# A change to a kernel

A Trainium2 kernel in raw Bass. Each change is traced through the code before it is run; then its result is given, and at the end why.

## The inputs

From the reference program:

~~~python
kernel_name = 'mk_gnn_ffn_d1_gnn_r32_990c88'
~~~

The reference program's inputs, by name, type and shape:

~~~text
x: float32 [3125, 256]
src: int32 [50000]
dst: int32 [50000]
L0_gnn_Wq: float32 [256, 256]
L0_gnn_bq: float32 [256]
L0_gnn_Wk: float32 [256, 256]
L0_gnn_bk: float32 [256]
L0_gnn_Wv: float32 [256, 256]
L0_gnn_bv: float32 [256]
L0_gnn_Wo: float32 [256, 256]
L0_gnn_bo: float32 [256]
L0_gnn_W1: float32 [256, 512]
L0_gnn_b1: float32 [512]
L0_gnn_W2: float32 [512, 256]
L0_gnn_b2: float32 [256]
L0_gnn_bn1_g: float32 [256]
L0_gnn_bn1_b: float32 [256]
L0_gnn_bn2_g: float32 [256]
L0_gnn_bn2_b: float32 [256]
L0_ffn_router_w1: float32 [256, 128]
L0_ffn_router_b1: float32 [128]
L0_ffn_router_w2: float32 [128, 6]
L0_ffn_router_b2: float32 [6]
L0_ffn_expert_w1: float32 [6, 256, 256]
L0_ffn_expert_b1: float32 [6, 256]
L0_ffn_expert_w2: float32 [6, 256, 256]
L0_ffn_expert_b2: float32 [6, 256]
L0_ffn_expert_w3: float32 [6, 256, 256]
L0_ffn_expert_b3: float32 [6, 256]
~~~

## The kernel

This version passes the check below. Parts that the changes do not touch are left out, as marked.

~~~python
from contextlib import ExitStack
import concourse.bass as bass
from concourse import mybir
F32 = mybir.dt.float32
BF16 = mybir.dt.bfloat16
I32 = mybir.dt.int32
ALU = mybir.AluOpType
ACT = mybir.ActivationFunctionType
X = mybir.AxisListType.X
P = 128
N = 3125
D = 256
DC = D // P
HEADS = 8
HD = D // HEADS
E = 50000
NT = -(-N // P)
NTAIL = N - (NT - 1) * P
ET = -(-E // P)
ETAIL = E - (ET - 1) * P
SB = 16
BATCHES = -(-(ET + NT - 1) // SB)
STEPS = BATCHES * SB
TC = 98
TCH = -(-ET // TC)
TB = 4
ROW = D + HEADS
HOME = ROW + HEADS
AGG = HOME
G = 4
NG = SB // G
PARTS = 3
RING = 3
BANKS = 3
BIG = 1e30
FAR = 65536.0
EPS = 1e-5
NEG_SLOPE = 0.2
NC = 448
NCH = -(-N // NC)
NCT = N - (NCH - 1) * NC
FF = 512
FC = FF // P
NEXP = 6
RH = 128
S = 2 * P
ETILES = (2 * N + NEXP * (S - 1)) // S
SLOTC = ETILES * S // P
EMAX = -(-N // S)
WEXP = 2 * DC * D + 2 * DC
def bcast(ap, shape):
    return ap.to_broadcast(shape)
def in_pairs(eng, n, body, peel=1):
    for j in range(min(2 * peel, n)):
        body(j, j % 2)
    if n // 2 > peel:
        with eng.Fori(peel, n // 2) as i:
            body(i * 2, 0)
            body(i * 2 + 1, 1)
    if n % 2 and n > 2 * peel:
        body(n - 1, 0)
class Alloc:
    def __init__(self, nc, ctx, phase):
        self.nc, self.ctx, self.phase = nc, ctx, phase
    def sb(self, name, shape, dt=F32):
        return self.ctx.enter_context(self.nc.sbuf_tensor(f"{self.phase}_{name}", shape, dt))
    def ps(self, name, shape, dt=F32):
        return self.ctx.enter_context(self.nc.psum_tensor(f"{self.phase}_{name}", shape, dt))
    def sem(self, name):
        return self.ctx.enter_context(self.nc.semaphore(f"{self.phase}_{name}"))
def apart(eng, passed):
    eng.sem_inc(passed, 1)
class Chain:
    def __init__(self, eng, sem):
        self.eng, self.sem, self.n = eng, sem, 0
    def link(self, ins):
        self.mark(ins)
        self.join()
    def mark(self, ins):
        ins.then_inc(self.sem, 1)
        self.n = self.n + 1
    def join(self):
        self.eng.wait_ge(self.sem, self.n)
# ... lines 84 to 107 left out
    def _(sp):
        def store_row(j, k):
            sp.wait_ge(row_ready, j + 1)
            sp.dma_start(io["table"][bass.ds(j * P, P), :], qkv[:, k, 2 * D:]).then_inc(row_out[k], 16)
        in_pairs(sp, NT, store_row)
        sp.wait_ge(row_out[0], 16 * ((NT + 1) // 2))
        sp.wait_ge(row_out[1], 16 * (NT // 2))
    @block.gpsimd
    def _(pool):
        def keep_xnT(j, k):
            pool.wait_ge(xnT_ready, j + 1)
            apart(pool, go)
            nc.gpsimd.tensor_copy(xnT[:, :, bass.ds(j * P, P)],
                                  xnT_ring[:, k, :].rearrange("p (c n) -> p c n", c=DC)).then_inc(xnT_kept, 1)
        in_pairs(pool, NT, keep_xnT)
    @block.scalar
    def _(act):
        def normalize(j, k):
            if not isinstance(j, int) or j >= 2:
                act.wait_ge(xnT_done, j - 1)
                apart(act, act_passed)
            row = bass.ds(j, 1)
            nc.scalar.activation(xn[:, k, :], xN[:, row, :].rearrange("p a d -> p (a d)"), ACT.Identity,
                                 bias=offset[:, row], scale=rstd[:, row]).then_inc(xn_ready, 1)
        def evacuate(j, k):
            act.wait_ge(xnT_done, j + 1)
            if not isinstance(j, int) or j >= 2:
                act.wait_ge(xnT_kept, j - 1)
                act.wait_ge(qkv_done, j - 1)
            nc.scalar.copy(xnT_ring[:, k, :], psT[k][:, 0:D]).then_inc(xnT_ready, 1)
        def keep_s(j, k):
            act.wait_ge(row_ready, j + 1)
            apart(act, act_passed)
            nc.scalar.copy(sTab[:, bass.ds(j, 1), :].rearrange("p a h -> p (a h)"), qkv[:, k, 3 * D:]).then_inc(s_kept, 1)
        def step(j, k):
            evacuate(j, k)
            normalize(j + 2, k)
            keep_s(j - 2, k)
# ... lines 146 to 168 left out
        def heads(j, k):
            c.n = base + 2 * j
            dve.wait_ge(qkv_done, j + 1)
            if not isinstance(j, int) or j >= 2:
                dve.wait_ge(row_out[k], (j - k) * 8)
                dve.wait_ge(s_kept, j - 1)
            c.link(nc.vector.tensor_tensor(qkv[:, k, 0:3 * D], psQKV[k][:, 0:3 * D], bias[:], ALU.add))
            c.link(nc.vector.scalar_tensor_tensor(qk[:, k, :], qkv[:, k, 0:D], float(HD) ** -0.5, qkv[:, k, D:2 * D], ALU.mult, ALU.mult))
            nc.vector.tensor_reduce(qkv[:, k, 3 * D:], qk[:, k, :].rearrange("p (h c) -> p h c", h=HEADS), X, ALU.add).then_inc(row_ready, 1)
# ... lines 178 to 180 left out
        def transpose(j, k):
            pe.wait_ge(xn_ready, j + 1)
            if not isinstance(j, int) or j >= 2:
                pe.wait_ge(xnT_ready, j - 1)
            for c in range(DC):
                last = nc.tensor.transpose(psT[k][:, c * P:(c + 1) * P], xn[:, k, c * P:(c + 1) * P], ident[:])
            last.then_inc(xnT_done, 1)
# ... lines 188 to 197 left out
        def step(j, k):
            if not isinstance(j, int) or j + 1 < NT:
                transpose(j + 1, 1 - k)
            product(j, k)
        in_pairs(pe, NT, step)
def plan_steps(nc, a, io, keep, plan, nodes, home):
# ... lines 204 to 257 left out
    LASTP = ET - 1 - (TCH - 1) * TC
# ... lines 259 to 297 left out
    def _(act):
        act.wait_ge(var_ready, 1)
        nc.scalar.activation(xstd[:], xvar[:], ACT.Sqrt).then_inc(std_ready, 1)
# ... lines 301 to 371 left out
        c.mark(nc.vector.tensor_scalar(plan["through"][:], t1[:], -1.0, BIG, ALU.add, ALU.mult))
# ... lines 373 to 390 left out
def load_dense_weights(nc, sp, sem, io, wts):
    for name, key in (("Wo", "wo"), ("W1", "w1"), ("W2", "w2"), ("router_w1", "rw1")):
        sp.dma_start(wts[key][:], io[name].rearrange("(c p) n -> p c n", p=P)).then_inc(sem, 16)
    sp.dma_start(wts["rw2"][:], io["router_w2"]).then_inc(sem, 16)
# ... lines 395 to 402 left out
def run_steps(nc, a, io, keep, plan, home, wts, vself):
    ident, sTab = keep["ident"], keep["sTab"]
    rows = [a.sb(f"rows{i}", [P, SB, AGG]) for i in range(RING)]
    away = a.sb("away", [P, 2, G, P], BF16)
    hot16 = a.sb("hot16", [P, RING, NG, G, P], BF16)
    hotT = a.sb("hotT", [P, 2, G, P], BF16)
    sParts = a.sb("s_parts", [P, NT + 1, PARTS, HEADS], BF16)
# ... lines 410 to 417 left out
    ends = a.sb("ends", [P, 2, SB])
    ahead = [a.sb(f"ahead{i}", [HEADS, SB + 1]) for i in range(RING)]
    behind = a.sb("behind", [HEADS, SB + 1])
    join = a.sb("join_max", [HEADS, 2, SB])
# ... lines 422 to 431 left out
    change = a.sb("change", [1, HEADS])
    ident16 = a.sb("ident16", [P, P], BF16)
    dst = plan["dst"]
    early = vself[:].rearrange("p j d -> p (j d)")
    dstB = early[:, 0:2 * TB * P].rearrange("p (k b s h) -> p k b s h", k=2, b=TB, h=HEADS)
    dstTs, differs = (early[:, n * 2 * TB * P:(n + 1) * 2 * TB * P].rearrange("p (k b e) -> p k b e", k=2, b=TB) for n in (1, 2))
    psHot = [a.ps(f"psHot{i}", [P, G, P], BF16) for i in range(2)]
    psD = a.ps("psD", [P, SB, PARTS * HEADS])
    psHome = [a.ps(f"psHome{i}", [P, 512]) for i in range(BANKS)]
    psJoin = a.ps("psJoin", [P, 512])
    psS = psJoin[:, 0:P]
    psM = psS.rearrange("p (s h) -> p s h", h=HEADS)
    psEnds = psJoin[0:HEADS, 128:128 + 2 * SB].rearrange("p (q s) -> p q s", q=2)
    psOuter = psJoin[:, 192:192 + 2 * SB].rearrange("p (q s) -> p q s", q=2)
    psWas = psJoin[0:1, 256:256 + HEADS]
    psRatio = psJoin[:, 320:320 + HEADS]
    psExp = a.ps("psExp", [P, SB, HEADS])
    psDT = [psHome[i][:].rearrange("p (b e) -> p b e", e=P) for i in range(2)]
    dstB_ready = a.sem("dstB_ready")
    dT_done = a.sem("dT_done")
    dT_copied = a.sem("dT_copied")
    differs_ready = a.sem("differs_ready")
    edge_ready = a.sem("edge_ready")
    gathered = [[a.sem(f"gathered{i}_{g}") for g in range(NG)] for i in range(RING)]
    weights_in = a.sem("weights_in")
    start = a.sem("start")
    away_ready = a.sem("away_ready")
    home_hot_ready = a.sem("home_hot_ready")
    hot_ready = a.sem("hot_ready")
    hotT_done = a.sem("hotT_done")
    hotT_ready = a.sem("hotT_ready")
    sd_done = a.sem("sd_done")
    sd_ready = a.sem("sd_ready")
    ss_ready = a.sem("ss_ready")
    ssT_done = a.sem("ssT_done")
    ssT_ready = a.sem("ssT_ready")
    ends_ready = a.sem("ends_ready")
    ends_done = a.sem("ends_done")
    join_ready = a.sem("join_ready")
    outer_done = a.sem("outer_done")
    runT_ready = a.sem("runT_ready")
    run_done = a.sem("run_done")
    arg_ready = a.sem("arg_ready")
    exp_ready = a.sem("exp_ready")
    was_ready = a.sem("was_ready")
    ratio_ready = a.sem("ratio_ready")
    change_ready = a.sem("change_ready")
    change_done = a.sem("change_done")
    rescaled = a.sem("rescaled")
    msg_ready = a.sem("msg_ready")
    home_done = a.sem("home_done")
    home_added = a.sem("home_added")
    chain = a.sem("dve_chain")
    act_passed = a.sem("act_passed")
    block = a.ctx.enter_context(nc.Block())
    def past(b, first=1):
        return not isinstance(b, int) or b >= first
    def more(b, n):
        return not isinstance(b, int) or b + n < BATCHES
    def in_rounds(eng, body):
        for b in range(BATCHES):
            body(b, b % RING, b // RING)
    def windows(engine, b, g):
        _, w = nc.values_load_multi_w_load_instructions(
            plan["windowI"][0:1, bass.ds(b * SB + g * G, G)], engines=[engine], min_val=0, max_val=NT,
            skip_runtime_bounds_check_because="a step minus its tile is a window")
        return w
    @block.gpsimd
    def _(pool):
        for b in range(BATCHES):
            for s in range(SB):
                if b >= RING and s % G == 0:
                    pool.wait_ge(home_done, (b - RING) * SB + s + G)
                pool.indirect_dma_start(rows[b % RING][:, s, 0:ROW], None, io["table"],
                                        bass.IndirectOffsetOnAxis(plan["srcI"][:, b * SB + s:b * SB + s + 1], 0)).then_inc(gathered[b % RING][s // G], 16)
    @block.sync
    def _(sp):
        load_dense_weights(nc, sp, weights_in, io, wts)
        sp.wait_ge(start, 3)
        sp.dma_start(vself[:], io["table"].rearrange("(j p) n -> p j n", p=P)[:, :, 0:D]).then_inc(weights_in, 16)
        sp.wait_ge(weights_in, 16 * (15 + 2 * NEXP))
    groups = [range(b, min(b + TB, BATCHES)) for b in range(0, BATCHES, TB)]
    def spread_heads(g):
        k, n = g % 2, len(groups[g])
        cols = dst[:, groups[g][0] * SB:(groups[g][-1] + 1) * SB].rearrange("p (b s) -> p b s", s=SB)
        nc.scalar.copy(dstB[:, k, 0:n, :, :], bcast(cols.unsqueeze(3), [P, n, SB, HEADS])).then_inc(dstB_ready, 1)
    def run_edges(act):
        spread_heads(0)
        spread_heads(1)
        for g, members in enumerate(groups):
            k, n = g % 2, len(members)
            act.wait_ge(dT_done, g + 1)
            if g >= 2:
                act.wait_ge(differs_ready, g - 1)
            nc.scalar.copy(dstTs[:, k, 0:n, :], psDT[k][:, 0:n, :]).then_inc(dT_copied, 1)
            if g + 2 < len(groups):
                spread_heads(g + 2)
            act.wait_ge(differs_ready, g + 1)
            nc.scalar.activation(plan["edgeBack"][:, members[0]:members[-1] + 1, P - 1:0:-1], differs[:, k, 0:n, 0:P - 1],
                                 ACT.Copy, scale=-BIG).then_inc(edge_ready, 1)
    @block.scalar
    def _(act):
        def make_hot(x, k, g):
            if past(x, RING):
                act.wait_ge(hotT_done, x * NG - RING * NG + g + 1)
            apart(act, act_passed)
            for s in range(G):
                last = nc.scalar.activation(away[:, g % 2, s, :], plan["iota"][:], ACT.Abs, bias=plan["negRel"][:, bass.ds(x * SB + g * G + s, 1)])
            last.then_inc(away_ready, 1)
            act.wait_ge(away_ready, x * NG + g + 1)
            nc.scalar.activation(hot16[:, k, g, :, :], away[:, g % 2, :, :], ACT.Relu, bias=1.0, scale=-1.0).then_inc(hot_ready, 1)
        def copy_scores(x, k, r):
            for g in range(NG):
                act.wait_ge(gathered[k][g], r * (16 * G) + 16 * G)
            if past(x):
                act.wait_ge(arg_ready, x)
            nc.scalar.copy(ss[:], rows[k][:, :, D:ROW]).then_inc(ss_ready, 1)
        def copy_scores_T(x):
            act.wait_ge(ssT_done, x + 1)
            nc.scalar.copy(ssT[:], psS).then_inc(ssT_ready, 1)
        def copy_hot(x, g):
            act.wait_ge(hotT_done, x * NG + g + 1)
            if past(x) or g >= 2:
                act.wait_ge(sd_done, x * NG + g - 1)
            nc.scalar.copy(hotT[:, g % 2, :, :], psHot[g % 2][:]).then_inc(hotT_ready, 1)
        def exponent(x, k):
            act.wait_ge(was_ready, x + 1)
            nc.scalar.activation(ratio[:], wasr[:], ACT.Exp).then_inc(ratio_ready, 1)
            act.wait_ge(arg_ready, x + 1)
            nc.scalar.activation(psExp[:], ar[:], ACT.Exp).then_inc(exp_ready, 1)
            nc.scalar.activation(rows[k][:, :, D:ROW], ar[:], ACT.Exp).then_inc(exp_ready, 1)
        def home_hot(b, k, g):
            if past(b) or g >= 2:
                act.wait_ge(home_done, b * SB + g * G - G)
            act.wait_ge(hot_ready, b * NG + g + 1)
            nc.scalar.copy(hotHome[:, g % 2, :, :], hot16[:, k, g, :, :]).then_inc(home_hot_ready, 1)
        def batch(b, k, r):
            x, kx = b + 1, (k + 1) % RING
            home_hot(b, k, 1)
            if more(b, 1):
                copy_hot(x, 0)
                copy_hot(x, 1)
            home_hot(b, k, 2)
            if more(b, 1):
                copy_scores(x, kx, r + (k + 1) // RING)
                copy_scores_T(x)
            if more(b, 2):
                make_hot(b + 2, (k + 2) % RING, 0)
            if more(b, 1):
                copy_hot(x, 2)
                copy_hot(x, 3)
            home_hot(b, k, 3)
            if more(b, 2):
                make_hot(b + 2, (k + 2) % RING, 1)
            if more(b, 1):
                exponent(x, kx)
                home_hot(x, kx, 0)
            if more(b, 2):
                make_hot(b + 2, (k + 2) % RING, 2)
                make_hot(b + 2, (k + 2) % RING, 3)
        run_edges(act)
        for g in range(NG):
            make_hot(0, 0, g)
        for g in range(NG):
            copy_hot(0, g)
        copy_scores(0, 0, 0)
        copy_scores_T(0)
        make_hot(1, 1, 0)
        make_hot(1, 1, 1)
        exponent(0, 0)
        home_hot(0, 0, 0)
        make_hot(1, 1, 2)
        make_hot(1, 1, 3)
        in_rounds(act, batch)
    LINKS = 15
    @block.vector
    def _(dve):
        c = Chain(dve, chain)
        nc.vector.tensor_copy(ident16[:], ident[:]).then_inc(start, 1)
        c.link(nc.vector.tensor_copy(sParts[:, :, 0, :], sTab[:]))
        c.link(nc.vector.tensor_tensor(sRest[:], sTab[:], sParts[:, :, 0, :], ALU.subtract))
        c.link(nc.vector.tensor_copy(sParts[:, :, 1, :], sRest[:]))
        c.link(nc.vector.tensor_tensor(sRest[:], sRest[:], sParts[:, :, 1, :], ALU.subtract))
        nc.vector.tensor_copy(sParts[:, :, 2, :], sRest[:]).then_inc(start, 1)
        c.mark(nc.vector.memset(ahead[RING - 1][:, SB:SB + 1], -BIG))
        c.mark(nc.vector.memset(behind[:, SB:SB + 1], -BIG))
        for g, members in enumerate(groups):
            k, n = g % 2, len(members)
            dve.wait_ge(dT_copied, g + 1)
            if g >= 2:
                dve.wait_ge(edge_ready, g - 1)
                c.join()
            nc.vector.tensor_tensor(differs[:, k, 0:n, 0:P - 1], dstTs[:, k, 0:n, 1:P], dstTs[:, k, 0:n, 0:P - 1], ALU.not_equal).then_inc(differs_ready, 1)
            dve.wait_ge(differs_ready, g + 1)
            c.mark(nc.vector.tensor_scalar(plan["edge"][:, members[0]:members[-1] + 1, 1:P], differs[:, k, 0:n, 0:P - 1], -BIG, None, ALU.mult))
        dve.wait_ge(edge_ready, len(groups))
        c.join()
        apart(dve, start)
        base = c.n
        def add_home(b, k, s, w):
            n = b * SB + s
            dve.wait_ge(home_done, n + 1)
            if s:
                dve.wait_ge(home_added, n)
            else:
                dve.wait_ge(rescaled, b * 2 + 2)
            h = home[:, bass.ds(w, 1), :].rearrange("p a d -> p (a d)")
            nc.vector.tensor_tensor(h, h, psHome[(k * SB + s) % BANKS][:, 0:HOME], ALU.add).then_inc(home_added, 1)
        def local_maxima(x):
            c.n = base + x * LINKS
            dve.wait_ge(ssT_ready, x + 1)
            c.link(nc.vector.tensor_tensor_scan(fwd[:], edges_of(x), ssT[:], -BIG, ALU.add, ALU.max))
            c.link(nc.vector.tensor_tensor_scan(local[:, ::-1], back_of(x), fwd[:, ::-1], -BIG, ALU.add, ALU.max))
            nc.vector.tensor_tensor(ends[:], bcast(plan["ofStep"][:].unsqueeze(1), [P, 2, SB]),
                                    bcast(local[:, ::P - 1].unsqueeze(2), [P, 2, SB]), ALU.mult).then_inc(ends_ready, 1)
        def edges_of(x):
            return plan["edge"][:, bass.ds(x, 1), :].rearrange("p a e -> p (a e)")
        def back_of(x):
            return plan["edgeBack"][:, bass.ds(x, 1), :].rearrange("p a e -> p (a e)")
        def join_steps(x, k):
            c.n = base + x * LINKS + 2
            t = bass.ds(x * SB, SB)
            f = ahead[k]
            dve.wait_ge(ends_done, x + 1)
            c.link(nc.vector.tensor_copy(f[:, 0:1], ahead[(k + RING - 1) % RING][:, SB:SB + 1]))
            c.mark(nc.vector.tensor_tensor_scan(f[:, 1:SB + 1], plan["through"][:, t], psEnds[:, 1, :], f[:, 0:1], ALU.add, ALU.max))
            c.link(nc.vector.tensor_tensor_scan(behind[:, SB - 1::-1], plan["throughBack"][:, bass.ds(x, 1), :].rearrange("h a s -> h (a s)"),
                                                psEnds[:, 0, ::-1], -BIG, ALU.add, ALU.max))
            nc.vector.tensor_tensor(join[:, 0, :], f[:, 0:SB], plan["linked"][:, t], ALU.add).then_inc(join_ready, 1)
            nc.vector.tensor_tensor(join[:, 1, :], behind[:, 1:SB + 1], plan["linked"][:, bass.ds(x * SB + 1, SB)], ALU.add).then_inc(join_ready, 1)
        def run_maxima(x):
            c.n = base + x * LINKS + 5
            dve.wait_ge(outer_done, x + 1)
            c.link(nc.vector.tensor_tensor(picked[:], psOuter, bcast(plan["ofStep"][:].unsqueeze(1), [P, 2, SB]), ALU.mult))
            c.link(nc.vector.tensor_reduce(outer[:], picked[:], X, ALU.add))
            c.link(nc.vector.tensor_tensor_scan(fwd[:], edges_of(x), local[:], outer[:, 0:1], ALU.add, ALU.max))
            if past(x):
                dve.wait_ge(run_done, x)
            nc.vector.tensor_tensor_scan(runT[:, ::-1], back_of(x), fwd[:, ::-1], outer[:, 1:2], ALU.add, ALU.max).then_inc(runT_ready, 1)
        def dst_scores(x):
            dve.wait_ge(sd_done, x * NG + NG)
            nc.vector.tensor_reduce(sd[:], psD[:].rearrange("p s (t h) -> p s h t", t=PARTS), X, ALU.add).then_inc(sd_ready, 1)
        def edge_scores(x):
            c.n = base + x * LINKS + 8
            dve.wait_ge(sd_ready, x + 1)
            dve.wait_ge(ss_ready, x + 1)
            if past(x):
                dve.wait_ge(exp_ready, x * 2)
            c.mark(nc.vector.tensor_tensor(at[:], ss[:], sd[:], ALU.add))
            dve.wait_ge(run_done, x + 1)
            c.mark(nc.vector.tensor_tensor(am[:], psM, sd[:], ALU.add))
            c.mark(nc.vector.tensor_tensor(was[:], psWas, sd[0:1, 0, :], ALU.add))
        def leaky_scores(x, k):
            c.n = base + x * LINKS + 11
            c.join()
            c.mark(nc.vector.scalar_tensor_tensor(al[:], at[:], NEG_SLOPE, at[:], ALU.mult, ALU.max))
            c.mark(nc.vector.scalar_tensor_tensor(am[:], am[:], NEG_SLOPE, am[:], ALU.mult, ALU.max))
            c.mark(nc.vector.scalar_tensor_tensor(wasl[:], was[:], NEG_SLOPE, was[:], ALU.mult, ALU.max))
            last = bcast(plan["isLast"][:, bass.ds(x * SB, SB)].unsqueeze(2), [P, SB, HEADS])
            c.mark(nc.vector.tensor_tensor(rows[k][:, :, ROW:AGG], psM, last, ALU.mult))
        def exponents(x):
            c.n = base + x * LINKS + 15
            c.join()
            if past(x):
                dve.wait_ge(ratio_ready, x)
            nc.vector.tensor_tensor(wasr[:], wasl[:], am[0:1, 0, :], ALU.subtract).then_inc(was_ready, 1)
            nc.vector.tensor_tensor(ar[:], al[:], am[:], ALU.subtract).then_inc(arg_ready, 1)
        def messages(b, k, g):
            if g == 0:
                dve.wait_ge(exp_ready, b * 2 + 1)
            v = rows[k][:, g * G:g * G + G, 0:D].rearrange("p s (h c) -> p s h c", h=HEADS)
            ex = bcast(psExp[:, g * G:g * G + G, :].unsqueeze(3), [P, G, HEADS, HD])
            nc.vector.tensor_tensor(v, v, ex, ALU.mult).then_inc(msg_ready, 1)
        def changes(x):
            dve.wait_ge(ratio_ready, x + 1)
            if past(x):
                dve.wait_ge(change_done, x)
            nc.vector.scalar_tensor_tensor(change[:], ratio[:], -1.0, bcast(plan["link"][0:1, bass.ds(x * SB, 1)], [1, HEADS]),
                                           ALU.add, ALU.mult).then_inc(change_ready, 1)
        def rescale(b, w):
            dve.wait_ge(change_done, b + 1)
            if past(b):
                dve.wait_ge(home_added, b * SB)
            h = home[:, bass.ds(w, 1), :].rearrange("p a d -> p (a d)")
            v = h[:, 0:D].rearrange("p (h c) -> p h c", h=HEADS)
            nc.vector.scalar_tensor_tensor(v, bcast(psRatio.unsqueeze(2), [P, HEADS, HD]), 1.0, v, ALU.add, ALU.mult).then_inc(rescaled, 1)
            nc.vector.scalar_tensor_tensor(h[:, D:ROW], psRatio, 1.0, h[:, D:ROW], ALU.add, ALU.mult).then_inc(rescaled, 1)
        def batch(b, k, r):
            x, kx = b + 1, (k + 1) % RING
            w = windows(mybir.EngineType.DVE, b, 0)
            rescale(b, w[0])
            add_home(b, k, 0, w[0])
            messages(b, k, 1)
            add_home(b, k, 1, w[1])
            add_home(b, k, 2, w[2])
            add_home(b, k, 3, w[3])
            if more(b, 1):
                local_maxima(x)
            w = windows(mybir.EngineType.DVE, b, 1)
            add_home(b, k, 4, w[0])
            messages(b, k, 2)
            add_home(b, k, 5, w[1])
            if more(b, 1):
                join_steps(x, kx)
            add_home(b, k, 6, w[2])
            w2 = windows(mybir.EngineType.DVE, b, 2)
            add_home(b, k, 7, w[3])
            if more(b, 1):
                run_maxima(x)
            add_home(b, k, 8, w2[0])
            messages(b, k, 3)
            add_home(b, k, 9, w2[1])
            if more(b, 1):
                dst_scores(x)
            add_home(b, k, 10, w2[2])
            if more(b, 1):
                edge_scores(x)
            add_home(b, k, 11, w2[3])
            if more(b, 1):
                leaky_scores(x, kx)
            w = windows(mybir.EngineType.DVE, b, 3)
            add_home(b, k, 12, w[0])
            if more(b, 1):
                exponents(x)
            add_home(b, k, 13, w[1])
            if more(b, 1):
                changes(x)
                messages(x, kx, 0)
            add_home(b, k, 14, w[2])
            add_home(b, k, 15, w[3])
        local_maxima(0)
        join_steps(0, 0)
        dst_scores(0)
        run_maxima(0)
        edge_scores(0)
        leaky_scores(0, 0)
        exponents(0)
        assert c.n == base + LINKS
        messages(0, 0, 0)
        changes(0)
        in_rounds(dve, batch)
    @block.tensor
    def _(pe):
        def transpose_scores(x):
            pe.wait_ge(ss_ready, x + 1)
            if past(x):
                pe.wait_ge(arg_ready, x)
            nc.tensor.transpose(psS, ss[:].rearrange("p s h -> p (s h)"), ident[:]).then_inc(ssT_done, 1)
        def transpose_hot(x, k, g):
            pe.wait_ge(hot_ready, x * NG + g + 1)
            if past(x) or g >= 2:
                pe.wait_ge(hotT_ready, x * NG + g - 1)
            for s in range(G):
                last = nc.tensor.transpose(psHot[g % 2][:, s, :], hot16[:, k, g, s, :], ident16[:])
            last.then_inc(hotT_done, 1)
        def look_up(x, g):
            w = windows(mybir.EngineType.PE, x, g)
            pe.wait_ge(hotT_ready, x * NG + g + 1)
            if g == 0 and past(x):
                pe.wait_ge(sd_ready, x)
            for s in range(g * G, g * G + G):
                last = nc.tensor.matmul(psD[:, s, :], hotT[:, g % 2, s % G, :],
                                        sParts[:, bass.ds(w[s % G], 1), :, :].rearrange("p a t h -> p (a t h)"), start=True, stop=True)
            last.then_inc(sd_done, 1)
        def step_ends(x):
            pe.wait_ge(ends_ready, x + 1)
            if past(x):
                pe.wait_ge(rescaled, x * 2)
            nc.tensor.matmul(psEnds, plan["ofHead"][:], ends[:], start=True, stop=True).then_inc(ends_done, 1)
        def step_outer(x):
            pe.wait_ge(join_ready, x * 2 + 2)
            nc.tensor.matmul(psOuter, plan["toHead"][:], join[:], start=True, stop=True)
            nc.tensor.matmul(psWas, join[:, 0, 0:1], ident[0:HEADS, 0:HEADS], start=True, stop=True).then_inc(outer_done, 1)
        def transpose_back(x):
            pe.wait_ge(runT_ready, x + 1)
            nc.tensor.transpose(psS, runT[:], ident[:]).then_inc(run_done, 1)
        def spread_change(x):
            pe.wait_ge(change_ready, x + 1)
            pe.wait_ge(home_hot_ready, x * NG + 1)
            nc.tensor.matmul(psRatio, hotHome[0:1, 0, 0, :], change[:], start=True, stop=True).then_inc(change_done, 1)
        def sum_steps(b, k, first, last):
            if first % G == 0:
                pe.wait_ge(exp_ready, b * 2 + 2)
                pe.wait_ge(msg_ready, b * NG + first // G + 1)
                pe.wait_ge(home_hot_ready, b * NG + first // G + 1)
            for s in range(first, last):
                n = b * SB + s
                if past(b) or s >= BANKS:
                    pe.wait_ge(home_added, n + 1 - BANKS)
                nc.tensor.matmul(psHome[(k * SB + s) % BANKS][:, 0:HOME], hotHome[:, s // G % 2, s % G, :], rows[k][:, s, :],
                                 start=True, stop=True).then_inc(home_done, 1)
        def batch(b, k, r):
            x, kx = b + 1, (k + 1) % RING
            if not more(b, 1):
                for g in range(NG):
                    sum_steps(b, k, g * G, g * G + G)
                return
            sum_steps(b, k, 0, 2)
            transpose_hot(x, kx, 0)
            transpose_hot(x, kx, 1)
            sum_steps(b, k, 2, 4)
            transpose_scores(x)
            look_up(x, 0)
            sum_steps(b, k, 4, 6)
            step_ends(x)
            look_up(x, 1)
            sum_steps(b, k, 6, 8)
            step_outer(x)
            transpose_hot(x, kx, 2)
            transpose_hot(x, kx, 3)
            sum_steps(b, k, 8, 9)
            look_up(x, 2)
            look_up(x, 3)
            sum_steps(b, k, 9, 10)
            transpose_back(x)
            sum_steps(b, k, 10, 12)
            sum_steps(b, k, 12, 16)
            spread_change(x)
        pe.wait_ge(start, 2)
        for g, members in enumerate(groups):
            pe.wait_ge(dstB_ready, g + 1)
            if g >= 2:
                pe.wait_ge(dT_copied, g - 1)
            for i in range(len(members)):
                last = nc.tensor.transpose(psDT[g % 2][:, i, :], dstB[:, g % 2, i, :, :].rearrange("p s h -> p (s h)"), ident[:])
            last.then_inc(dT_done, 1)
        pe.wait_ge(dT_copied, len(groups))
        transpose_hot(0, 0, 0)
        transpose_hot(0, 0, 1)
        look_up(0, 0)
        transpose_hot(0, 0, 2)
        look_up(0, 1)
        transpose_hot(0, 0, 3)
        look_up(0, 2)
        look_up(0, 3)
        transpose_scores(0)
        step_ends(0)
        step_outer(0)
        transpose_back(0)
        spread_change(0)
        in_rounds(pe, batch)
MC = 4
W = MC * P
CHUNKS = -(-NT // MC)
LASTT = NT - (CHUNKS - 1) * MC
LASTN = N - (CHUNKS - 1) * W
def in_chunks(eng, body):
    full = CHUNKS - 1
    for m in range(2):
        body(m, m % 2, MC, W)
    with eng.Fori(1, full // 2) as i:
        body(i * 2, 0, MC, W)
        body(i * 2 + 1, 1, MC, W)
    body(full, full % 2, LASTT, LASTN)
def later(m, first):
    return not isinstance(m, int) or m >= first
def merge_attention(nc, a, io, keep, home, vself, wts):
    ident, sTab, xnT = keep["ident"], keep["sTab"], keep["xnT"]
    al = a.sb("alpha", [P, 2, NT, HEADS])
    ex = a.sb("expo", [P, 2, NT, HEADS])
    mx = a.sb("mx", [P, NT, HEADS])
    den = a.sb("den", [P, NT, HEADS])
    attn = a.sb("attn", [P, 2, MC, D])
    selfp = a.sb("selfp", [P, 2, MC, D])
    attnT = a.sb("attnT", [P, 2, DC, W])
    stats = wts["stats1"]
    psT = [[a.ps(f"psAT{k}{i}", [P, 512]) for i in range(2)] for k in range(2)]
    psO = [[a.ps(f"psO{k}{i}", [P, 512]) for i in range(2)] for k in range(2)]
    chain = a.sem("chain")
    arg_ready = a.sem("arg_ready")
    exp_ready = a.sem("exp_ready")
    scales_ready = a.sem("scales_ready")
    self_ready = a.sem("self_ready")
    attn_ready = a.sem("attn_ready")
    aT_done = a.sem("aT_done")
    aT_ready = a.sem("aT_ready")
    proj_done = a.sem("proj_done")
    resid_done = a.sem("resid_done")
    block = a.ctx.enter_context(nc.Block())
    chunks = [(m, m % 2, min(MC, NT - m * MC)) for m in range(CHUNKS)]
    heads = lambda v: v.rearrange("p j (h c) -> p j h c", h=HEADS)
    @block.gpsimd
    def _(pool):
        pool.wait_ge(scales_ready, 1)
        for m, k, tiles in chunks:
            if m >= 2:
                pool.wait_ge(attn_ready, m - 1)
            t = slice(m * MC, m * MC + tiles)
            nc.gpsimd.tensor_tensor(heads(selfp[:, k, 0:tiles, :]), heads(vself[:, t, :]),
                                    bcast(ex[:, 1, t, :].unsqueeze(3), [P, tiles, HEADS, HD]), ALU.mult).then_inc(self_ready, 1)
    @block.scalar
    def _(act):
        act.wait_ge(arg_ready, 1)
        nc.scalar.activation(ex[:], al[:], ACT.Exp).then_inc(exp_ready, 1)
        for m, k, tiles in chunks:
            for c in range(DC):
                act.wait_ge(aT_done, m * DC + c + 1)
                if m >= 2 and c == 0:
                    act.wait_ge(proj_done, (m - 1) * DC)
                nc.scalar.copy(attnT[:, k, c, 0:tiles * P], psT[k][c][:, 0:tiles * P]).then_inc(aT_ready, 1)
    @block.tensor
    def _(pe):
        def transpose(m, k, tiles):
            pe.wait_ge(attn_ready, m + 1)
            for c in range(DC):
                if m >= 2:
                    pe.wait_ge(aT_ready, (m - 2) * DC + c + 1)
                for j in range(tiles):
                    last = nc.tensor.transpose(psT[k][c][:, j * P:(j + 1) * P], attn[:, k, j, c * P:(c + 1) * P], ident[:])
                last.then_inc(aT_done, 1)
        def project(m, k, tiles):
            pe.wait_ge(aT_ready, m * DC + DC)
            for o in range(DC):
                if m >= 2:
                    pe.wait_ge(resid_done, (m - 2) * DC + o + 1)
                for c in range(DC):
                    last = nc.tensor.matmul(psO[k][o][:, 0:tiles * P], wts["wo"][:, c, o * P:(o + 1) * P],
                                            attnT[:, k, c, 0:tiles * P], start=(c == 0), stop=(c == DC - 1))
                last.then_inc(proj_done, 1)
        transpose(*chunks[0])
        for m in range(CHUNKS):
            if m + 1 < CHUNKS:
                transpose(*chunks[m + 1])
            project(*chunks[m])
    @block.vector
    def _(dve):
        c = Chain(dve, chain)
        c.mark(nc.vector.tensor_scalar(al[:, 0], home[:, 0:NT, D:ROW], 0.5, -BIG, ALU.is_lt, ALU.mult))
        c.mark(nc.vector.tensor_tensor(al[:, 1], sTab[:, 0:NT, :], sTab[:, 0:NT, :], ALU.add))
        c.mark(nc.vector.tensor_tensor(den[:], home[:, 0:NT, ROW:HOME], sTab[:, 0:NT, :], ALU.add))
        c.join()
        c.link(nc.vector.tensor_tensor(al[:, 0], al[:, 0], den[:], ALU.add))
        c.link(nc.vector.scalar_tensor_tensor(al[:], al[:], NEG_SLOPE, al[:], ALU.mult, ALU.max))
        c.link(nc.vector.tensor_tensor(mx[:], al[:, 0], al[:, 1], ALU.max))
        nc.vector.tensor_tensor(al[:], al[:], bcast(mx[:].unsqueeze(1), [P, 2, NT, HEADS]), ALU.subtract).then_inc(arg_ready, 1)
        dve.wait_ge(exp_ready, 1)
        c.link(nc.vector.tensor_tensor(den[:], home[:, 0:NT, D:ROW], ex[:, 0], ALU.mult))
        c.link(nc.vector.tensor_tensor(den[:], den[:], ex[:, 1], ALU.add))
        c.link(nc.vector.reciprocal(mx[:], den[:]))
        nc.vector.tensor_tensor(ex[:], ex[:], bcast(mx[:].unsqueeze(1), [P, 2, NT, HEADS]), ALU.mult).then_inc(scales_ready, 1)
        dve.wait_ge(scales_ready, 1)
        def combine(m, k, tiles):
            t = slice(m * MC, m * MC + tiles)
            if m >= 2:
                dve.wait_ge(aT_done, (m - 1) * DC)
            out = attn[:, k, 0:tiles, :]
            c.link(nc.vector.tensor_tensor(heads(out), heads(home[:, t, 0:D]), bcast(ex[:, 0, t, :].unsqueeze(3), [P, tiles, HEADS, HD]), ALU.mult))
            dve.wait_ge(self_ready, m + 1)
            nc.vector.tensor_tensor(out, out, selfp[:, k, 0:tiles, :], ALU.add).then_inc(attn_ready, 1)
        def residual(m, k, tiles):
            for o in range(DC):
                dve.wait_ge(proj_done, m * DC + o + 1)
                h = xnT[:, o, m * W:m * W + tiles * P]
                nc.vector.scalar_tensor_tensor(h, psO[k][o][:, 0:tiles * P], wts["bo"][:, o:o + 1], h, ALU.add, ALU.add).then_inc(resid_done, 1)
            nodes = min(W, N - m * W)
            for o in range(DC):
                dve.wait_ge(resid_done, m * DC + o + 1)
                nc.vector.bn_stats(stats[:, o, m, :], xnT[:, o, m * W:m * W + nodes])
        combine(*chunks[0])
        combine(*chunks[1])
        for m in range(CHUNKS):
            if m + 2 < CHUNKS:
                combine(*chunks[m + 2])
            residual(*chunks[m])
def batch_norm_scale(nc, c, dve, act_sems, stats, norm, gain, shift):
    var_ready, std_ready = act_sems
    for o in range(DC):
        c.mark(nc.vector.bn_aggr(norm["mv"][:, o, :], stats[:, o, :, :]))
    c.join()
    nc.vector.tensor_scalar(norm["var"][:], norm["mv"][:, :, 1], EPS, None, ALU.add).then_inc(var_ready, 1)
    dve.wait_ge(std_ready, 1)
    c.link(nc.vector.reciprocal(norm["var"][:], norm["std"][:]))
    c.link(nc.vector.tensor_tensor(norm["scale"][:], norm["var"][:], gain, ALU.mult))
    c.link(nc.vector.tensor_tensor(norm["var"][:], norm["mv"][:, :, 0], norm["scale"][:], ALU.mult))
    c.link(nc.vector.tensor_tensor(norm["shift"][:], shift, norm["var"][:], ALU.subtract))
def feed_forward(nc, a, io, keep, wts):
# ... lines 1008 to 1038 left out
    def _(pool):
        nc.gpsimd.memset(wts["xN"][:, NT - 1, :], 0.0).then_inc(tail_zero, 1)
    @block.scalar
    def _(act):
        act.wait_ge(var_ready, 1)
        nc.scalar.activation(norm["std"][:], norm["var"][:], ACT.Sqrt).then_inc(std_ready, 1)
        def relu(m, k, tiles, nodes):
            for f in range(FC):
                act.wait_ge(ff_done, m * FC + f + 1)
                if later(m, 2) and f == 0:
                    act.wait_ge(y_done, m * DC - DC)
                nc.scalar.activation(hidden[:, k, f, 0:nodes], psF[f][:, 0:nodes], ACT.Relu,
                                     bias=wts["b1"][:, f:f + 1]).then_inc(relu_done, 1)
        in_chunks(act, relu)
    @block.tensor
    def _(pe):
        def up(m, k, tiles, nodes):
            pe.wait_ge(h_ready, m + 1)
            for f in range(FC):
                if later(m, 1):
                    pe.wait_ge(relu_done, m * FC + f + 1 - FC)
                for c in range(DC):
                    last = nc.tensor.matmul(psF[f][:, 0:nodes], wts["w1"][:, c, f * P:(f + 1) * P],
                                            xnT[:, c, bass.ds(m * W, nodes)], start=(c == 0), stop=(c == DC - 1))
                last.then_inc(ff_done, 1)
        def down(m, k, tiles, nodes):
            for o in range(DC):
                if later(m, 2):
                    pe.wait_ge(y_added, m * DC + o + 1 - 2 * DC)
                for f in range(FC):
                    if o == 0:
                        pe.wait_ge(relu_done, m * FC + f + 1)
                    last = nc.tensor.matmul(psY[2 * k + o][:, 0:nodes], wts["w2"][:, f, o * P:(o + 1) * P],
                                            hidden[:, k, f, 0:nodes], start=(f == 0), stop=(f == FC - 1))
                last.then_inc(y_done, 1)
        def chunk(m, k, tiles, nodes):
            up(m, k, tiles, nodes)
            down(m, k, tiles, nodes)
# ... lines 1077 to 1081 left out
        def normalize(m, k, tiles, nodes):
            for o in range(DC):
                h = xnT[:, o, bass.ds(m * W, nodes)]
                last = nc.vector.tensor_scalar(h, h, norm["scale"][:, o:o + 1], norm["shift"][:, o:o + 1], ALU.mult, ALU.add)
            last.then_inc(h_ready, 1)
        in_chunks(dve, normalize)
        def add(m, k, tiles, nodes):
            for o in range(DC):
                dve.wait_ge(y_done, m * DC + o + 1)
                h = xnT[:, o, bass.ds(m * W, nodes)]
                nc.vector.scalar_tensor_tensor(h, psY[2 * k + o][:, 0:nodes], wts["b2"][:, o:o + 1], h, ALU.add, ALU.add).then_inc(y_added, 1)
                dve.wait_ge(y_added, m * DC + o + 1)
                apart(dve, passed)
                last = nc.vector.bn_stats(wts["stats2"][:, o, bass.ds(m, 1), :].rearrange("p a s -> p (a s)"), h)
        in_chunks(dve, add)
def route_nodes(nc, a, io, keep, wts, routed):
# ... lines 1098 to 1156 left out
    before = a.sb("before", [P, P], BF16)
# ... lines 1158 to 1186 left out
    HOTG = 10
    @block.sync
    def _(sp):
        for m, k, tiles in chunks:
            sp.wait_ge(x2_ready, m + 1)
            sp.dma_start(io["x2"][m * W:m * W + tiles * P, :].rearrange("(j p) d -> p j d", p=P), x2[:, k, 0:tiles, :]).then_inc(x2_out[k], 16)
        sp.wait_ge(x2_out[0], 16 * ((CHUNKS + 1) // 2))
        sp.wait_ge(x2_out[1], 16 * (CHUNKS // 2))
# ... lines 1195 to 1212 left out
        def shift_y(m, k, tiles):
            if m >= 2:
                act.wait_ge(yT_done, m - 1)
            for o in range(DC):
                last = nc.scalar.activation(y[:, k, o, 0:tiles * P], xnT[:, o, m * W:m * W + tiles * P], ACT.Identity,
                                            bias=norm["shift"][:, o:o + 1], scale=norm["scale"][:, o:o + 1])
            last.then_inc(y_ready, 1)
        def ln_std(m, k, tiles):
            act.wait_ge(var_ready, m + 2)
            t = slice(m * MC, m * MC + tiles)
            nc.scalar.activation(sdv[:, t], va[:, t], ACT.Sqrt).then_inc(std_ready, 1)
        def copy_x2T(m, k, tiles):
            for c in range(DC):
                act.wait_ge(x2T_done, m * DC + c + 1)
                if m >= 2 and c == 0:
                    act.wait_ge(r_done, m - 1)
                nc.scalar.copy(x2T[:, k, c, 0:tiles * P], psX[c][:, 0:tiles * P]).then_inc(x2T_ready, 1)
        def router_relu(m, k, tiles):
            act.wait_ge(r_done, m + 1)
            if m >= 2:
                act.wait_ge(l_done, m - 1)
            nc.scalar.activation(rh[:, k, 0:tiles * P], psR[:, 0:tiles * P], ACT.Relu, bias=wts["rb1"][:, 0:1]).then_inc(r_relu, 1)
# ... lines 1235 to 1248 left out
        def transpose_y(m, k, tiles):
            pe.wait_ge(y_ready, m + 1)
            if m >= 2:
                pe.wait_ge(x1_ready, m)
            for j in range(tiles):
                for c in range(DC):
                    last = nc.tensor.transpose(psY[k][j // 2][:, (j % 2) * D + c * P:(j % 2) * D + (c + 1) * P], y[:, k, c, j * P:(j + 1) * P], ident[:])
            last.then_inc(yT_done, 1)
        def transpose_x2(m, k, tiles):
            pe.wait_ge(x2_ready, m + 1)
            for c in range(DC):
                if m >= 1:
                    pe.wait_ge(x2T_ready, (m - 1) * DC + c + 1)
                for j in range(tiles):
                    last = nc.tensor.transpose(psX[c][:, j * P:(j + 1) * P], x2[:, k, j, c * P:(c + 1) * P], ident[:])
                last.then_inc(x2T_done, 1)
        def router(m, k, tiles):
            pe.wait_ge(x2T_ready, m * DC + DC)
            if m >= 1:
                pe.wait_ge(r_relu, m)
            for c in range(DC):
                last = nc.tensor.matmul(psR[:, 0:tiles * P], wts["rw1"][:, c, :], x2T[:, k, c, 0:tiles * P], start=(c == 0), stop=(c == DC - 1))
            last.then_inc(r_done, 1)
        def logits(m, k, tiles):
            pe.wait_ge(r_relu, m + 1)
            for j in range(tiles):
                t = m * MC + j
                last = nc.tensor.matmul(psL[:, t * 8:t * 8 + NEXP], rh[:, k, j * P:(j + 1) * P], wts["rw2"][:], start=True, stop=True)
            last.then_inc(l_done, 1)
# ... lines 1278 to 1414 left out
def run_experts(nc, a, io, keep, wts, routed):
# ... lines 1416 to 1418 left out
    GRING = 3
# ... lines 1420 to 1446 left out
    def expert(engine, i):
        _, e = nc.values_load_multi_w_load_instructions(
            expertI[0:1, i:i + 1], engines=[engine], min_val=0, max_val=NEXP - 1,
            skip_runtime_bounds_check_because="the smaller of a count of experts and the last expert")
        return e[0]
# ... lines 1452 to 1471 left out
        def gather(i):
            if i >= GRING:
                pool.wait_ge(xT_done, i - GRING + 1)
            for b in range(2):
                col = 2 * i + b
                pool.indirect_dma_start(xg[:, i % GRING, b, :], None, io["x2"],
                                        bass.IndirectOffsetOnAxis(gatherI[:, col:col + 1], 0)).then_inc(gathered[i % GRING], 16)
        def scatter(i):
            for b in range(2):
                col = 2 * i + b
                pool.wait_ge(zo_ready, col + 1)
                pool.indirect_dma_start(io["mixed"], bass.IndirectOffsetOnAxis(scatterI[:, col:col + 1], 0),
                                        zo[:, i % 2, b, :], None).then_inc(zo_out[i % 2], 16)
# ... lines 1485 to 1494 left out
        def keep_T(i):
            act.wait_ge(xT_done, i + 1)
            if i >= 2:
                act.wait_ge(up_done, 2 * (i - 1))
            nc.scalar.copy(xgT[:, i % 2, :, :].rearrange("p c s -> p (c s)"), psT[i % 2][:]).then_inc(xT_ready, 1)
# ... lines 1500 to 1515 left out
    def _(dve):
        c = Chain(dve, chain)
        def weights(i):
            e = expert(mybir.EngineType.DVE, i)
            if i >= 2:
                dve.wait_ge(mid_done, 2 * (i - 1))
                dve.wait_ge(mid_relu, 2 * (i - 1))
            nc.vector.tensor_copy(wbuf[:, i % 2, :], ew12[:, bass.ds(e, 1), :].rearrange("p a n -> p (a n)")).then_inc(w_ready, 1)
            return e
        def rows_out(i, e):
            if i >= 2:
                dve.wait_ge(zo_out[i % 2], 32 * (i // 2))
            for b in range(2):
                dve.wait_ge(e_done, 2 * i + b + 1)
                nc.vector.tensor_tensor(zo[:, i % 2, b, :], psE[b][:, 0:D],
                                        eb3[:, bass.ds(e, 1), :].rearrange("p a n -> p (a n)"), ALU.add).then_inc(zo_ready, 1)
# ... lines 1532 to 1549 left out
    def _(pe):
        def transpose(i):
            pe.wait_ge(gathered[i % GRING], 32 * (i // GRING + 1))
            if i >= 2:
                pe.wait_ge(xT_ready, i - 1)
            for c in range(DC):
                for b in range(2):
                    last = nc.tensor.transpose(psT[i % 2][:, c * S + b * P:c * S + (b + 1) * P], xg[:, i % GRING, b, c * P:(c + 1) * P], ident[:])
            last.then_inc(xT_done, 1)
# ... lines 1559 to 1573 left out
        def rows(i):
            e = expert(mybir.EngineType.PE, i)
            pe.wait_ge(mid_relu, 2 * i + 2)
            for b in range(2):
# ... lines 1578 to 1592 left out
def build(nc, io):
    with ExitStack() as ctx:
        a = Alloc(nc, ctx, "all")
        io["table"] = nc.dram_tensor("node_table", [NT * P, ROW], F32, kind="Internal").ap()
        io["x2"] = nc.dram_tensor("x2_rows", [NT * P, D], F32, kind="Internal").ap()
        io["mixed"] = nc.dram_tensor("expert_rows", [(2 * NT + SLOTC) * P, D], F32, kind="Internal").ap()
        keep = dict(xnT=a.sb("xnT", [P, DC, NT * P]), sTab=a.sb("sTab", [P, NT + 1, HEADS]), ident=a.sb("ident", [P, P]))
        wts = dict(wo=a.sb("wo", [P, DC, D]), w1=a.sb("w1", [P, DC, FF]), w2=a.sb("w2", [P, FC, D]),
                   rw1=a.sb("rw1", [P, DC, RH]), rw2=a.sb("rw2", [RH, NEXP]), rb1=a.sb("rb1", [RH, 1]),
                   rb2=a.sb("rb2", [P, NEXP]), eb1=a.sb("eb1", [P, NEXP, DC]), eb2=a.sb("eb2", [P, NEXP, DC]),
# ... lines 1603 to 1614 left out
                            through=b.sb("through", [HEADS, STEPS]), throughBack=b.sb("throughBack", [HEADS, BATCHES, SB]),
# ... lines 1616 to 1642 left out
_GNN = ["Wq", "bq", "Wk", "bk", "Wv", "bv", "Wo", "bo", "W1", "b1", "W2", "b2", "bn1_g", "bn1_b", "bn2_g", "bn2_b"]
_FFN = ["router_w1", "router_b1", "router_w2", "router_b2", "expert_w1", "expert_b1", "expert_w2", "expert_b2",
        "expert_w3", "expert_b3"]
_INS = {"x": "x", "src": "src", "dst": "dst"} | {f"L0_gnn_{n}": n for n in _GNN} | {f"L0_ffn_{n}": n for n in _FFN}
def kernel(**inputs):
    import numpy as _np
    import concourse.bacc as _bacc
    from concourse import mybir as _mybir
    from concourse.bass_utils import run_bass_kernel_spmd as _run
    nc = _bacc.Bacc("TRN2", target_bir_lowering=False, num_devices=1)
    arrays, io = {}, {}
    for name, short in _INS.items():
        a = _np.ascontiguousarray(inputs[name])
        arrays[f"in_{name}_dram"] = a
        io[short] = nc.dram_tensor(f"in_{name}_dram", a.shape, _mybir.dt.from_np(a.dtype), kind="ExternalInput").ap()
    io["out"] = nc.dram_tensor("out_0_dram", (N, D), _mybir.dt.float32, kind="ExternalOutput").ap()
# ... lines 1659 to 1662 left out
~~~

## The check

Each version is built for the chip and then run in the instruction-level simulator with its race detector on. The run must end, and the outputs must be finite and agree with the reference within bounds. A version can fail by a data race, a semaphore race, a deadlock, NaN or inf, wrong values, a read of memory that it has not written, or a refusal by the build. The simulator fills memory that was never written with NaN and refuses most reads of bytes that still belong to an earlier tile. The race detector takes semaphore waits and drains, with what follows from them, as order. Queue order serves between TensorE's matmuls and transposes, except in the row-tile case below; on another engine it does not order a compute instruction's write after an earlier compute instruction's read, whatever the distance. It also counts as data races, when nothing orders them, two engines on one PSUM bank and 32-partition quadrant, reads included; two matmuls from different row tiles of one tiling mode into one bank and quadrant; and two Pool instructions in which different Q7 cores both read or both write the same 16 partitions, the cores being counted from each operand's start partition. A wait on an engine's compute instruction covers its earlier compute instructions. Most reads of SBUF or PSUM bytes last written under another tensor's name are refused, padding included.

## Change 1, to the kernel above

~~~diff
--- before.py
+++ after.py
@@ -569,25 +569,24 @@
             x, kx = b + 1, (k + 1) % RING
             home_hot(b, k, 1)
             if more(b, 1):
+                copy_scores(x, kx, r + (k + 1) // RING)
                 copy_hot(x, 0)
                 copy_hot(x, 1)
+                copy_scores_T(x)
             home_hot(b, k, 2)
-            if more(b, 1):
-                copy_scores(x, kx, r + (k + 1) // RING)
-                copy_scores_T(x)
             if more(b, 2):
                 make_hot(b + 2, (k + 2) % RING, 0)
+                make_hot(b + 2, (k + 2) % RING, 1)
             if more(b, 1):
                 copy_hot(x, 2)
                 copy_hot(x, 3)
             home_hot(b, k, 3)
             if more(b, 2):
-                make_hot(b + 2, (k + 2) % RING, 1)
+                make_hot(b + 2, (k + 2) % RING, 2)
             if more(b, 1):
+                home_hot(x, kx, 0)
                 exponent(x, kx)
-                home_hot(x, kx, 0)
             if more(b, 2):
-                make_hot(b + 2, (k + 2) % RING, 2)
                 make_hot(b + 2, (k + 2) % RING, 3)
         run_edges(act)
         for g in range(NG):
@@ -718,47 +717,48 @@
             nc.vector.scalar_tensor_tensor(h[:, D:ROW], psRatio, 1.0, h[:, D:ROW], ALU.add, ALU.mult).then_inc(rescaled, 1)
         def batch(b, k, r):
             x, kx = b + 1, (k + 1) % RING
-            w = windows(mybir.EngineType.DVE, b, 0)
-            rescale(b, w[0])
-            add_home(b, k, 0, w[0])
+            w0 = windows(mybir.EngineType.DVE, b, 0)
+            rescale(b, w0[0])
+            add_home(b, k, 0, w0[0])
             messages(b, k, 1)
-            add_home(b, k, 1, w[1])
-            add_home(b, k, 2, w[2])
-            add_home(b, k, 3, w[3])
+            add_home(b, k, 1, w0[1])
+            add_home(b, k, 2, w0[2])
             if more(b, 1):
                 local_maxima(x)
-            w = windows(mybir.EngineType.DVE, b, 1)
-            add_home(b, k, 4, w[0])
+            w1 = windows(mybir.EngineType.DVE, b, 1)
+            add_home(b, k, 3, w0[3])
             messages(b, k, 2)
-            add_home(b, k, 5, w[1])
+            add_home(b, k, 4, w1[0])
             if more(b, 1):
                 join_steps(x, kx)
-            add_home(b, k, 6, w[2])
-            w2 = windows(mybir.EngineType.DVE, b, 2)
-            add_home(b, k, 7, w[3])
+            add_home(b, k, 5, w1[1])
+            add_home(b, k, 6, w1[2])
             if more(b, 1):
                 run_maxima(x)
+            w2 = windows(mybir.EngineType.DVE, b, 2)
+            add_home(b, k, 7, w1[3])
+            messages(b, k, 3)
             add_home(b, k, 8, w2[0])
-            messages(b, k, 3)
+            if more(b, 1):
+                dst_scores(x)
             add_home(b, k, 9, w2[1])
             if more(b, 1):
-                dst_scores(x)
+                edge_scores(x)
             add_home(b, k, 10, w2[2])
             if more(b, 1):
-                edge_scores(x)
+                leaky_scores(x, kx)
+            w3 = windows(mybir.EngineType.DVE, b, 3)
             add_home(b, k, 11, w2[3])
             if more(b, 1):
-                leaky_scores(x, kx)
-            w = windows(mybir.EngineType.DVE, b, 3)
-            add_home(b, k, 12, w[0])
-            if more(b, 1):
                 exponents(x)
-            add_home(b, k, 13, w[1])
+            add_home(b, k, 12, w3[0])
             if more(b, 1):
                 changes(x)
+            add_home(b, k, 13, w3[1])
+            if more(b, 1):
                 messages(x, kx, 0)
-            add_home(b, k, 14, w[2])
-            add_home(b, k, 15, w[3])
+            add_home(b, k, 14, w3[2])
+            add_home(b, k, 15, w3[3])
         local_maxima(0)
         join_steps(0, 0)
         dst_scores(0)
@@ -776,6 +776,7 @@
             pe.wait_ge(ss_ready, x + 1)
             if past(x):
                 pe.wait_ge(arg_ready, x)
+                pe.wait_ge(rescaled, x * 2)
             nc.tensor.transpose(psS, ss[:].rearrange("p s h -> p (s h)"), ident[:]).then_inc(ssT_done, 1)
         def transpose_hot(x, k, g):
             pe.wait_ge(hot_ready, x * NG + g + 1)
@@ -784,8 +785,7 @@
             for s in range(G):
                 last = nc.tensor.transpose(psHot[g % 2][:, s, :], hot16[:, k, g, s, :], ident16[:])
             last.then_inc(hotT_done, 1)
-        def look_up(x, g):
-            w = windows(mybir.EngineType.PE, x, g)
+        def look_up(x, g, w):
             pe.wait_ge(hotT_ready, x * NG + g + 1)
             if g == 0 and past(x):
                 pe.wait_ge(sd_ready, x)
@@ -829,19 +829,21 @@
             sum_steps(b, k, 0, 2)
             transpose_hot(x, kx, 0)
             transpose_hot(x, kx, 1)
+            transpose_scores(x)
+            w0, w1 = (windows(mybir.EngineType.PE, x, g) for g in (0, 1))
             sum_steps(b, k, 2, 4)
-            transpose_scores(x)
-            look_up(x, 0)
+            look_up(x, 0, w0)
             sum_steps(b, k, 4, 6)
             step_ends(x)
-            look_up(x, 1)
+            look_up(x, 1, w1)
+            w2, w3 = (windows(mybir.EngineType.PE, x, g) for g in (2, 3))
             sum_steps(b, k, 6, 8)
             step_outer(x)
             transpose_hot(x, kx, 2)
             transpose_hot(x, kx, 3)
             sum_steps(b, k, 8, 9)
-            look_up(x, 2)
-            look_up(x, 3)
+            look_up(x, 2, w2)
+            look_up(x, 3, w3)
             sum_steps(b, k, 9, 10)
             transpose_back(x)
             sum_steps(b, k, 10, 12)
@@ -858,12 +860,12 @@
         pe.wait_ge(dT_copied, len(groups))
         transpose_hot(0, 0, 0)
         transpose_hot(0, 0, 1)
-        look_up(0, 0)
+        look_up(0, 0, windows(mybir.EngineType.PE, 0, 0))
         transpose_hot(0, 0, 2)
-        look_up(0, 1)
+        look_up(0, 1, windows(mybir.EngineType.PE, 0, 1))
         transpose_hot(0, 0, 3)
-        look_up(0, 2)
-        look_up(0, 3)
+        look_up(0, 2, windows(mybir.EngineType.PE, 0, 2))
+        look_up(0, 3, windows(mybir.EngineType.PE, 0, 3))
         transpose_scores(0)
         step_ends(0)
         step_outer(0)
~~~

### Trace

1. The diff, hunk by hunk, in its order.
- ACT `batch`: `copy_scores(x)` moves ahead of `copy_hot(x, 0)`, and `copy_scores_T(x)` ahead of `home_hot(b, k, 2)`. `make_hot(b + 2)` for g=1 and g=2 come earlier, and `home_hot(x, kx, 0)` precedes `exponent`. Buffers include ss, ssT, hotT, hot16, away, hotHome, psJoin, psHot.
- DVE `batch`: window lists become w0 to w3. `local_maxima` now follows add 2, `join_steps` add 4, `run_maxima` add 6, `dst_scores` add 8, `edge_scores` add 9, `leaky_scores` add 10, `exponents` add 11, `changes` add 12 and `messages(x, kx, 0)` add 13. `messages(b, k, 2)` precedes add 4, and `messages(b, k, 3)` precedes add 8.
- PE `transpose_scores`: a new wait `rescaled, x * 2`.
- PE `look_up`: takes `w`.
- PE `batch`: `transpose_scores(x)` moves before sums 2 and 3, and windows load in pairs.
- PE prologue: windows are passed inline.

2. ACT `away`, two halves. Does `make_hot` g=2 overwrite `away[0]` while g=0's Relu reads it? The g=1 call waits `away_ready, x * NG + g + 1`; its activations follow g=0's Relu, and a wait covers earlier instructions. The sequence of `make_hot` calls is still 0,1,2,3, so the same holds for g=3 against g=1 and across batches.

3. hot16 slot (b+2)%3 = (b-1)%3. PE reads end at `hotT_done, x * NG - RING * NG + g + 1`. ACT's own reads in `home_hot(b-1, ·)` lie in batch b-1 or before, and an `away_ready` wait on a later ACT instruction follows each one before the rewrite.

4. hotHome. `home_hot(x, kx, 0)` waits `home_done` ≥ 16x-4 = 16b+12, so sums 8 to 11 from half 0 are finished. `spread_change(b)` also read half 0 and sits earlier on PE. Its new place before `exponent` alters neither wait.

5. ss and ssT. `copy_scores(x)` waits `arg_ready, x`. `exponents(b)` follows the reads of `ss` by `at`, and by then PE's `transpose_scores(b)` is done through the ssT chain. `ssT` is rewritten after `ssT_done, x + 1`; that transpose waited `arg_ready, x`, which is later than the scan of `ssT` for b. hotT keeps its `sd_done` waits.

6. Bank psJoin, the sensitive one. psS, psEnds, psOuter, psWas and psRatio share it. Formerly `transpose_scores(x)` came after sum 3, whose wait `home_added` ≥ 16b+1 covered `rescale(b)` reading psRatio. Now it follows only sums 0 and 1: sum 1 waits `home_added` ≥ 16b-1, which does not cover it. Does PE write the bank while DVE reads psRatio? The new line `pe.wait_ge(rescaled, x * 2)` asks for 2b+2, and `rescale(b)` brings the count to exactly 2b+2 with its two instructions. Earlier readers of psM are covered by `arg_ready, x`. For x=1 this is rescaled ≥ 2, from `rescale(0)`. The prologue x=0 needs none, as nothing has read psRatio.

7. The rest of psJoin for batch x. ACT reads psS after `ssT_done`; this also puts it after `rescale(b)`. `step_ends` waits `ends_ready`, which follows `ssT_ready`. `step_outer` waits both `join_ready`, behind the linked psEnds reads. `transpose_back` waits `runT_ready`, after `picked` has been linked. `spread_change` waits `change_ready`; `changes(x)` follows `exponents(x)`, whose join covers the reads of psM and psWas. All readers and writers of the bank alternate under waits.

8. Other PSUM. psD: `look_up(x, 0)` waits `sd_ready, x`; `dst_scores(x)` waits sd_done 4x+4. psExp: ACT writes after `arg_ready, x + 1`, and `messages(b, k, 3)` is ahead of `exponents(x)` on DVE, so its read is covered. psHome: each sum but the first three of batch 0 waits `home_added, n + 1 - BANKS`. psHot waits are untouched.

9. The chain count. The order local 0 to 2, join 2 to 5, run 5 to 8, edge 8 to 11, leaky 11 to 15, exponents at 15 is kept, and `messages`, `add_home` and `changes` do not use `chain`. Each absolute value still matches. The overwrites of fwd, local, sd, behind and at follow joins or semaphore waits on later DVE instructions. `ar` is guarded by `exp_ready, x * 2`, and `wasr` by `ratio_ready, x`.

10. Can the three orders deadlock? Middle batch b, written as steps s of b:
- PE sums 0,1, then `transpose_hot(x, 0/1)` on old hotT_ready counts. `transpose_scores` needs ss (ACT, after `home_hot(b, 1)`, whose wait is 16b) and `rescale(b)`, which needs `change_done` b+1 from the end of batch b-1. Met.
- ACT `copy_hot(x, 0/1)` needs hotT_done 4x+1 and 4x+2, issued before that transpose. `copy_scores_T` then runs, and `home_hot(b, 2)` needs home_done 16b+4. PE sums 2 and 3 need add 0 at most.
- DVE add 2 needs sum 2; `local_maxima` needs ssT. PE sums 4,5 need adds up to 2, all ahead of `local_maxima`, then `step_ends`.
- DVE adds 3,4 need sums 3,4; `join_steps` needs `step_ends`. PE sum 7 needs add 4, which precedes `join_steps`. `step_outer` follows.
- DVE adds 5,6; `run_maxima` needs `step_outer`. PE sum 8 needs add 5, msg 4b+3 (`messages(b, 2)`, before add 4) and `home_hot(b, 2)`. `look_up` 2 and 3 need `copy_hot(x, 2/3)`; the two `make_hot` calls ahead of them wait only for old counts.
- PE sum 9 needs add 6, which is before `run_maxima`. `transpose_back` needs runT. Sums 10,11 need adds 7,8. `dst_scores` after add 8 needs `look_up` 3, ahead of sum 9.
- `edge_scores` needs run_done, before sum 10. Adds 10, 11 follow sums 10, 11. `home_hot(x, 0)` needs 16b+12, and sum 11 needs only add 8.
- `exponent` needs `exponents(x)`, after add 11. Sum 12 needs msg 4b+4 (before add 8) and `home_hot(b, 3)`, waiting 16b+8. `changes` needs ratio after add 12; add 13 needs sum 13, which needs add 10. `spread_change` comes last.
No cycle is left.

11. Ends. For b=0, ACT has already made hot for batch 1 in the prologue, and arg_ready ≥ 1 is met. At b = BATCHES-1, the `more(b, 1)` guards skip all x work; PE sums groups straight through and the DVE adds 0 to 15 with messages 1 to 3 remain, msg 4b+4 preceding add 8.

12. Registers and indices. DVE holds w0 and w1 together, eight values, as w and w2 were before. PE holds eight: w0,w1 are used up before w2,w3 load. Add s uses w(s//4)[s%4] throughout, and `look_up(x, g, w)` gets group g's windows. Every call site of `look_up` has the third argument. PE loads windowI after the same prior phase as before.

13. Semaphore races. `rescaled` has one incrementing engine; `rescale(x)` cannot run before `spread_change(x)`, later on PE than the new wait. The gathered counts for slot reuse follow home_done of the same slot, after the ACT wait.

14. Unprinted lines hold some allocations (ss, ssT, hotHome), whose shapes the diff does not touch. No fault was found. The riskiest access is the earlier transpose into psJoin against `rescale(b)` reading psRatio, closed by `pe.wait_ge(rescaled, x * 2)`. The forecast is a pass.

Verdict before the run: it passes the check (chance of passing: 92 in 100).

### Result

The version passed the check. It also gave the right result on a Trainium2 chip.

## Why change 1 passed

A near version failed with a data race:

~~~text
PsumBankConflict: PSUM bank conflict (core 0): PE WRITE(steps_psJoin) and the earlier DVE READ(steps_psJoin) both use PSUM bank 6, partitions 0-31, and nothing orders them: the earlier instruction is DVE instruction #235 and engine PE is only synchronized with DVE instructions through #233.
[cut]
~~~

From that version to this one:

~~~diff
--- before.py
+++ after.py
@@ -777,4 +777,5 @@
             if past(x):
                 pe.wait_ge(arg_ready, x)
+                pe.wait_ge(rescaled, x * 2)
             nc.tensor.transpose(psS, ss[:].rearrange("p s h -> p (s h)"), ident[:]).then_inc(ssT_done, 1)
         def transpose_hot(x, k, g):
@@ -846,5 +847,6 @@
             sum_steps(b, k, 9, 10)
             transpose_back(x)
-            sum_steps(b, k, 10, 16)
+            sum_steps(b, k, 10, 12)
+            sum_steps(b, k, 12, 16)
             spread_change(x)
         pe.wait_ge(start, 2)
~~~

The riskiest move is `transpose_scores(x)`, now issued after only sums 0 and 1 of batch b. It writes `psS`, which shares `psJoin` with the `psRatio` that both `rescale(b)` instructions read. Before the change it followed sum 3, whose wait `home_added` ≥ 16b+1 needs `add_home(b, k, 0)`. That add waits `rescaled` ≥ 2b+2, so the reads were over. After the move, sum 1 asks only for 16b-1, and `arg_ready, x` precedes `rescale(b)`. Neither covers those reads.

The added `pe.wait_ge(rescaled, x * 2)` asks for exactly 2b+2, the count after both reads. The near version lacks it and fails with a PE write to `steps_psJoin` against an earlier DVE read, bank 6. PE was synchronized through #233 while the read was #235. The message does not name the source lines; the pair is likely `psS` against the second `rescale` instruction, which reads `psRatio`. The near version also has `sum_steps(b, k, 10, 16)` in one call, which skips the three waits for steps 12 to 15 because `first % G` is not 0. Those waits guard `rows`, `psExp` work and `hotHome`, not `psJoin`, so this second difference is not the fault reported.

The deciding rule is in the message and in the Trainium skill's PSUM page: two engines on one bank and quadrant must be ordered, even at different columns.

No wait cycle arises: `rescale(b)` needs `change_done` b+1, from the previous PE batch or, for b=0, the prologue.

The trace in hindsight. The forecast was right. Step 6 decided it, with the thresholds 16b+1 before the move, 16b-1 after it and 2b+2 on the new wait. Steps 7 and 10 rightly closed the rest of the bank and the wait order. The pass in the simulator bears out the trace's findings on deadlock and hotHome for that run, and the chip run separately gave the right result. Step 14 rests partly on left-out allocations, as it says.

To carry over. When a TensorE write is moved earlier into a PSUM bank shared by several small views, recompute the largest semaphore counts PE has waited for at the new place. Check that they cover every other engine's last access to any view of the bank, not only the one written.
